# A change to a kernel

A Trainium2 kernel in raw Bass. Each change is traced through the code before it is run; then its result is given, and at the end why.

## The inputs

From the reference program:

~~~python
kernel_name = 'mk_xattn_ffn_d1_seqx_r8_8334b7'
~~~

The reference program's inputs, by name, type and shape:

~~~text
x: float32 [32, 56, 128]
ctx_1024: float32 [32, 1500, 128]
mask_Bx1xSxS2_ik1: int32 [32, 1, 56, 1500]
L0_xattn_Wq: float32 [128, 128]
L0_xattn_bq: float32 [128]
L0_xattn_Wk: float32 [128, 128]
L0_xattn_bk: float32 [128]
L0_xattn_Wv: float32 [128, 128]
L0_xattn_bv: float32 [128]
L0_xattn_Wo: float32 [128, 128]
L0_xattn_bo: float32 [128]
L0_ffn_w1: float32 [512, 128]
L0_ffn_w2: float32 [128, 512]
~~~

## The kernel

This version passes the check below. Parts that the changes do not touch are left out, as marked.

~~~python
from contextlib import ExitStack
import concourse.bass as bass
from concourse import mybir
F32 = mybir.dt.float32
F32R = mybir.dt.float32r
BF16 = mybir.dt.bfloat16
I32 = mybir.dt.int32
ALU = mybir.AluOpType
ACT = mybir.ActivationFunctionType
AX = mybir.AxisListType
B, SQ, D = 32, 56, 128
SK = 1500
H = 16
HD = D // H
FF = 4 * D
KC = 125
NC = SK // KC
SEG = 4 * KC
NSEG = SK // SEG
RT = 4
HT = H // RT
TR = HT * HD
QH = SQ // 2
UC = HT * QH
TC = 2 * UC
ONE = QH
PAIR = 2 * SQ
NW = NC // 2
NV = H // 2
VT = 4 * HD
VH = 2 * HD
NT = B * SQ // PAIR
BIG = float(2 ** 30)
TURN = (0, 1, 2, 0)
MAGIC = 1.5 * 2 ** 23
EPS = 1e-5
RSQRT_BITS = float(0x5F3759DF)
AHEAD = {"T": 2, "K": 2, "F": 2, "V": 1, "M": 1, "R": 1, "D": -1, "sum": 2, "some": 2, "neg": 1, "own": -1}
NGRP = 4
NBANK = 3
OF_PAIR = "OHGUY"
BANKED = "TKFVMRDOHGUYXQZWB"
TAKEN_BY_DVE = "FMRQZWDBOHUY"
COUNT = {"T": 3, "K": 3, "F": 1, "V": 3, "M": 24, "R": 1, "D": 1}
def order(text):
    tokens = []
    for word in text.split():
        kind = word.rstrip("0123456789")
        n = int(word[len(kind):] or 0)
        tokens += [("M", 3 * n + u) for u in range(3)] if kind == "M" else [(kind, n)]
    return tokens
STEADY = order("""
    own s0 T0 T1 D f0 M0 T2 S1 M1 P0 V0 S2 M2 K0 sum S3 M3 M4 some P1 V1 S4 M5 F K1 S5 M6 M7 neg K2 P2 R V2
""")
def with_more(more, ahead=(-1, 0, 1, 2), base=STEADY):
    at = {order(word)[0]: order(text) for word, text in more.items()}
    out = []
    for slot in base:
        if AHEAD.get(slot[0], 0) in ahead:
            out.append(slot)
        out += at.get(slot, [])
    return out
PROJECT = {"S1": "O", "P0": "rows0", "P1": "rows1"}
FEED_FORWARD = {"f0": "H", "S1": "G", "P0": "hid0", "V0": "hid1", "S3": "hid2", "some": "hid3", "P1": "U", "S4": "Y"}
LEAD = "T0 T1 T2 sum " + " ".join(f"M{n}" for n in range(8)) + " neg R some F K0 K1 K2 V0 V1 V2"
PASS = {
    "open": order("T0 T1 T2 X0 Q0 sum some F K0 K1 K2"),
# ... lines 68 to 77 left out
PREVIOUS = {"lead": "open", "first_even": "lead", "first_odd": "first_even", "even": "odd", "odd": "even",
            "last_even": "odd", "last_odd": "last_even", "tail": "last_odd"}
NG = 4
NP = 6
FLAT = {how: [s for s in PASS[how] if s[0] in BANKED] for how in PASS}
def banks(slots):
    bank = {s: (n - len(slots)) % NBANK for n, s in enumerate(slots)}
    return bank
BANK = {how: banks(FLAT[how]) for how in PASS}
def uses(how, bank):
    return sum(b == bank for b in BANK[how].values())
def fills_before(how, i, bank):
    first = sum(uses(h, bank) for h in ("open", "lead", "first_even", "first_odd"))
    body = uses("even", bank) + uses("odd", bank)
    if how in ("even", "odd"):
        return first + (i - 1) * body + (uses("even", bank) if how == "odd" else 0)
    order = ["open", "lead", "first_even", "first_odd", None, "last_even", "last_odd", "tail"]
    return sum((B // 2 - 2) * body if h is None else uses(h, bank) for h in order[:order.index(how)])
def before(how, slot):
    bank, at = BANK[how][slot], FLAT[how].index(slot)
    here = [s for s in FLAT[how][:at] if BANK[how][s] == bank]
    if here:
        return here[-1], 0
    if how == "open":
        return None, 0
    there = PREVIOUS[how]
    return [s for s in FLAT[there] if BANK[there][s] == bank][-1], 1
def xattn_ffn(nc, x, ctx_in, mask, wq, bq, wk, bk, wv, bv, wo, bo, w1, w2, out):
    es = ExitStack()
    with es:
        def sb(name, shape, dt=F32):
            return es.enter_context(nc.sbuf_tensor(name, shape, dt))
        def sem(name):
            return es.enter_context(nc.semaphore(name))
        ident = sb("ident", [128, 128])
        ident_bf = sb("ident_bf", [128, 128], BF16)
        ones_bf = sb("ones_bf", [128, 128], BF16)
        ones_f = sb("ones_f", [128, 128])
        head_of_row = sb("head_of_row", [128, 2, HT, QH])
        own_query = sb("own_query", [128, QH])
        mask_of = sb("mask_of", [128, 2, HT, QH], F32R)
# ... lines 119 to 146 left out
        mask_sb = sb("mask_sb", [128, 2, 2, SK], I32)
        ctx_t = sb("ctx_t", [D, 2, SK])
        keys = sb("keys", [D, 2, SK])
        keys_r = sb("keys_r", [D, 2, SK], F32R)
        masked = sb("masked", [128, 2, 2, SK], F32R)
        vals = sb("vals", [KC, NC, NV, 2, VH])
        qry = sb("qry", [D, 2, TC])
        qry_r = sb("qry_r", [D, 2, TC], F32R)
        shift = sb("shift", [128, 2, 2, UC], F32R)
        mask_sum_junk = sb("mask_sum_junk", [128, 2, SEG], BF16)
        mask_sum = sb("mask_sum", [128, 2])
        some_diag = sb("some_diag", [128, 2, QH], BF16)
        q_flag = sb("q_flag", [D, SQ])
        seg_max = sb("seg_max", [UC, 2, RT, NSEG])
# ... lines 161 to 175 left out
        ps_s = es.enter_context(nc.psum_tensor("ps_s", [128, RT, 512], F32))
        ps_v = es.enter_context(nc.psum_tensor("ps_v", [128, 512], F32))
        ps_p = es.enter_context(nc.psum_tensor("ps_p", [128, NBANK, 512], F32))
# ... lines 179 to 186 left out
        mask_loaded = [sem("mask_loaded0"), sem("mask_loaded1")]
# ... lines 188 to 190 left out
        bank_full = [sem(f"bank_full{k}") for k in range(NBANK)]
        ctx_t_ready = sem("ctx_t_ready")
        keys_ready = sem("keys_ready")
        keys_rounded = sem("keys_rounded")
        vals_ready = sem("vals_ready")
        mask_biased = sem("mask_biased")
        mask_summed = sem("mask_summed")
        some_diag_ready = sem("some_diag_ready")
        q_flag_ready = sem("q_flag_ready")
        qry_ready = sem("qry_ready")
        seg_done = sem("seg_done")
        neg_max_ready = sem("neg_max_ready")
        shift_ready = sem("shift_ready")
        scores_ready = [sem("scores_ready_low"), sem("scores_ready_high")]
# ... lines 205 to 211 left out
        bo_folded = sem("bo_folded")
# ... lines 213 to 223 left out
        bo_added = sem("bo_added")
# ... lines 225 to 234 left out
        def batch(i, off=0):
            return 2 * i + off, i + off // 2, off % 2
        def later(bt, n):
            b, k, p = bt
            return b + n, k + (p + n) // 2, (p + n) % 2
        def wait(e, semaphore, value):
            if not isinstance(value, int) or value > 0:
                e.wait_ge(semaphore, value)
# ... lines 243 to 251 left out
        def pair_of(st):
            return st[1] - 1
        def number(slot, st):
            kind, n = slot
            if kind in AHEAD:
                return (st[0] + AHEAD[kind]) * COUNT[kind] + n + 1
            return pair_of(st) + 1 if kind in OF_PAIR else n + 1
        def wait_bank_free(e, slot, how, st):
            last, ago = before(how, slot)
            if last is not None:
                e.wait_ge(left_bank[last[0]], number(last, later(st, -ago)))
        def wait_bank_full(e, slot, how, st):
            k = BANK[how][slot]
            turn = FLAT[how][:FLAT[how].index(slot) + 1]
            e.wait_ge(bank_full[k], fills_before(how, st[1], k) + sum(BANK[how][s] == k for s in turn))
        def steps(e, step):
            step(batch(0, 0), "first_even")
            step(batch(0, 1), "first_odd")
            with e.Fori(1, B // 2 - 1) as i:
                step(batch(i, 0), "even")
                step(batch(i, 1), "odd")
            step(batch(B // 2 - 1, 0), "last_even")
            step(batch(B // 2 - 1, 1), "last_odd")
        block = es.enter_context(nc.Block())
        @block.sync
        def _(sp):
            def load_mask(e, p, at_mask):
                rows = mask_flat[bass.ds(at_mask, SQ * SK)].rearrange("(m i k) -> i m k", m=2, k=SK)
                for t in range(RT):
                    part, cut = mask_sb[TR * t:TR * t + QH, p], SEG * TURN[t]
                    e.dma_start(part[:, :, 0:SK - cut], rows[:, :, cut:SK]).then_inc(mask_loaded[p], 16)
                    if cut:
                        e.dma_start(part[:, :, SK - cut:SK], rows[:, :, 0:cut]).then_inc(mask_loaded[p], 16)
            def load(bt):
                b, k, p = bt
                at_ctx, at_mask = b * (SK * D), b * (SQ * SK)
                turned, taken = NSEG * (b - 1), NSEG * (b - 1)
                if not isinstance(b, int):
                    at_ctx, at_mask = sp.snap(at_ctx), sp.snap(at_mask)
                    turned, taken = sp.snap(turned), sp.snap(taken)
                wait(sp, ctx_t_ready, turned)
                src = ctx_flat[bass.ds(at_ctx, SK * D)].rearrange("(c k d) -> k c d", k=KC, d=D)
                sp.dma_start(ctx_sb[:, p], src).then_inc(ctx_loaded[p], 16)
                if isinstance(b, int) and b < 2:
                    sp.wait_ge(mask_cleared, b + 1)
                wait(sp, mask_biased, taken)
                if isinstance(b, int) and b == 2:
                    sp.wait_ge(mask_summed, 2)
                load_mask(sp, p, at_mask)
            def store(bt):
                t, rows = pair_of(bt), PAIR * D
                at, added = t * rows, t + 1
                if not isinstance(t, int):
                    at, added = sp.snap(at), sp.snap(added)
                sp.wait_ge(out_ready, added)
                src = x_flat[:, bass.ds(t * D if isinstance(t, int) else sp.snap(t * D), D)]
                sp.dma_start(out_flat[bass.ds(at, rows)].rearrange("(r d) -> r d", d=D), src).then_inc(stored, 16)
            def step(bt):
                b, k, p = bt
                loop = not isinstance(b, int)
                if loop or b + 3 < B:
                    load(later(bt, 3))
                if p == 1 and (loop or b > 1):
                    store(bt)
# ... lines 316 to 332 left out
            for t in range(2):
                for g in range(4):
                    at = VH * (4 * t + g)
                    sp.dma_start(wo_rows[VT * g:VT * g + VH, t, :], wo[at:at + VH, :]).then_inc(wo_rows_loaded, 16)
            step(batch(0, 0))
            step(batch(0, 1))
# ... lines 339 to 343 left out
            store(batch(B // 2, 1))
            sp.wait_ge(stored, 16 * NT)
        N_WQ = 2
        N_WO = 3
        N_WO_ROWS = 8
        N_MASK = RT + sum(c > 0 for c in TURN)
        @block.gpsimd
        def _(pool):
            made = 0
            def put(ins):
                nonlocal made
                made += 1
                ins.then_inc(zeroed, 1)
                pool.wait_ge(zeroed, made)
            put(pool.memset(ident[:], 0.0))
            put(pool.affine_select(out=ident[:], in_=ident[:], compare_op=ALU.not_equal, fill=1.0,
                                   base=0, pattern=[[-1, 128]], channel_multiplier=1))
            put(pool.tensor_copy(ident_bf[:], ident[:]))
            for t in range(RT):
                rows = slice(TR * t, TR * (t + 1))
                put(pool.tensor_copy(own_query[rows], ident[rows, TR * t:TR * t + QH]))
            src = own_query[:].rearrange("p (m a i) -> p m a i", m=1, a=1).to_broadcast([128, 2, HT, QH])
            put(pool.tensor_scalar(mask_of[:], src, -BIG, None, ALU.mult))
            put(pool.memset(ones_f[:], 1.0))
            pool.tensor_copy(ones_bf[:], ones_f[:]).then_inc(consts, 1)
            pool.wait_ge(consts, 1)
            put(pool.memset(head_of_row[:], 1.0))
            for t in range(RT):
# ... lines 372 to 379 left out
            for a in range(2):
                put(pool.tensor_copy(den_of_row[:].rearrange("p (g a r) -> p g a r", g=4, a=2)[:, :, a, :],
                                     ident[:].rearrange("p (g a r) -> p g a r", g=4, a=2)[:, :, 1, :]))
            pool.memset(wo_rows[:], 0.0).then_inc(halves_known, 1)
            def query(bt):
                b, k, p = bt
                pool.wait_ge(q_flag_ready, b + 1)
                for low in range(2):
                    wait(pool, scores_ready[low], 2 * NW * (b - 1))
                src = q_flag[:].rearrange("p (m a i) -> p m a i", m=2, a=1).to_broadcast([D, 2, HT, QH])
                pool.tensor_tensor(qry[:, p].rearrange("p (m a i) -> p m a i", m=2, a=HT), head_of_row[:], src,
                                   ALU.mult).then_inc(qry_ready, 1)
                pool.tensor_tensor(qry_r[:, p].rearrange("p (m a i) -> p m a i", m=2, a=HT), head_of_row[:], src,
                                   ALU.mult).then_inc(qry_ready, 1)
            def round_keys(bt, n):
                b, k, p = bt
                at = slice(n * SEG, (n + 1) * SEG)
                pool.wait_ge(keys_ready, NSEG * b + n + 1)
                pool.tensor_tensor(keys_r[:, p, at], keys[:, p, at], ones_f[:, 0:1].to_broadcast([D, SEG]),
                                   ALU.mult).then_inc(keys_rounded, 1)
            def find_masked(bt):
                b, k, p = bt
                for n in range(NSEG):
                    at = slice(n * SEG, (n + 1) * SEG)
                    if isinstance(b, int) and n == 0:
                        pool.wait_ge(mask_loaded[p], 16 * N_MASK * (k + 1))
                    pool.tensor_scalar(masked[:, p, :, at], mask_sb[:, p, :, at], 0.0, None, ALU.is_equal)\
                        .then_inc(mask_biased, 1)
            def step(bt):
                round_keys(bt, 0)
                round_keys(bt, 1)
                query(bt)
                find_masked(bt)
                round_keys(bt, 2)
            find_masked(batch(0, 0))
            query(batch(0, 0))
            for n in range(NSEG):
                round_keys(batch(0, 0), n)
            step(batch(0, 1))
            step(batch(0, 2))
            pool.wait_ge(xn_ready, NGRP)
            pool.wait_ge(bo_folded, 1)
            bo_b = bo_sb[:].rearrange("p (a d) -> p a d", a=1).to_broadcast([PAIR, NT, D])
            pool.tensor_tensor(x_rows[:], x_rows[:], bo_b, ALU.add).then_inc(bo_added, 1)
            pool.wait_ge(bo_added, 1)
            step(batch(0, 3))
            with pool.Fori(2, B // 2) as i:
# ... lines 427 to 429 left out
        def _(act):
            act.dma_start(ctx_sb[:, 0], ctx_flat[0:SK * D].rearrange("(c k d) -> k c d", k=KC, d=D))\
                .then_inc(ctx_loaded[0], 16)
            act.dma_start(wk_sb[:], wk).then_inc(wk_loaded, 16)
            act.dma_start(bk_sb[:], bk.rearrange("(p a) -> p a", a=1)).then_inc(wk_loaded, 16)
            def sum_mask(bt):
                b, k, p = bt
                act.wait_ge(mask_loaded[p], 16 * N_MASK * (k + 1))
                wait(act, some_diag_ready, b)
                for m in range(2):
                    act.activation(mask_sum_junk[:, m], mask_sb[:, p, m, 0:SEG], ACT.Abs,
                                   accum_out=mask_sum[:, m:m + 1]).then_inc(mask_summed, 1)
            def take(slot, how, st):
                kind, n = slot
                b, k, p = later(st, AHEAD.get(kind, 0))
                if kind not in "TKVXG":
                    return
                bank = ps_p[:, BANK[how][slot], :]
                wait_bank_full(act, slot, how, st)
                if kind == "T":
                    act.activation(ctx_t[:, p, n * SEG:(n + 1) * SEG], bank[:, 0:SEG], ACT.Copy)\
                        .then_inc(ctx_t_ready, 1)
                elif kind == "X":
                    if n >= 2:
                        act.wait_ge(q_copied, n - 1)
                    act.activation(xnt[:, n % 2, :], bank[:, 0:4 * PAIR], ACT.Copy).then_inc(xn_copied, 1)
                elif kind == "G":
                    act.activation(gelu, bank[0:PAIR, :], ACT.Gelu, scale=row_stat[:, 13:14]).then_inc(gelu_done, 1)
                elif kind == "K":
                    for low in range(2):
                        wait(act, scores_ready[low], 2 * (NW * (b - 2) + 2 * (n + 1)))
                    act.activation(keys[:, p, n * SEG:(n + 1) * SEG], bank[:, 0:SEG], ACT.Identity,
                                   bias=bk_sb[:, 0:1]).then_inc(keys_ready, 1)
                else:
                    wait(act, pv_done, NSEG * (b - 1) + n + 1)
                    act.activation(vals[:, 4 * n:4 * n + 4, :, 0, :].rearrange("p c v r -> p (c v) r"),
                                   bank[0:KC, :].rearrange("p (v r) -> p v r", r=VH), ACT.Copy)\
                        .then_inc(vals_ready, 1)
            def exps(bt, n):
                b, k, p = bt
                wait(act, pv_done, NSEG * b + (2 * n + 1 - NP) // NG + 1)
                at = 2 * n % NP
                for low in range(2):
                    act.wait_ge(scores_ready[low], 2 * (NW * b + n + 1))
                    src = ps_s[0:KC, 2 * low:2 * low + 2, 0:2 * TC].rearrange("p t (j x) -> p t j x", j=2)
                    dst = probs[:, at:at + 2, 2 * low:2 * low + 2, :].rearrange("p j t x -> p t j x")
                    act.activation(dst, src, ACT.Exp).then_inc(exp_done, 1)
            def sum_weights():
                act.wait_ge(ff_loaded, 32)
                act.activation(wtern[:, 0, :], w1_sb[:].rearrange("p a i -> p (a i)"), ACT.Abs,
                               accum_out=wsum[:, 0:1]).then_inc(wsum_ready, 1)
                act.activation(wtern[:, 1, :], w2_sb[:], ACT.Abs, accum_out=wsum[:, 1:2]).then_inc(wsum_ready, 1)
            def step(bt, how):
                for slot in PASS[how]:
                    kind, n = slot
                    if kind in ("S", "f"):
                        exps(bt, n)
                    elif kind == "sum":
                        sum_mask(later(bt, 2))
                    elif kind == "abs":
                        sum_weights()
                    elif kind in BANKED:
                        take(slot, how, bt)
# ... lines 493 to 498 left out
        def _(pe):
            pe.wait_ge(consts, 1)
            def fill(slot, how, st):
# ... lines 502 to 536 left out
                if kind == "K":
                    pe.wait_ge(ctx_t_ready, NSEG * b + n + 1)
                if kind == "F":
                    pe.wait_ge(some_diag_ready, b + 1)
                if kind == "R":
# ... lines 542 to 557 left out
                elif kind == "R":
# ... lines 559 to 589 left out
                else:
                    for a in range(FF // D):
                        mm = pe.matmul(bank[0:PAIR, 0:D], hid_t[:, a, :], w2t[:, a, :],
                                       start=(a == 0), stop=(a == FF // D - 1))
                mm.then_inc(bank_full[BANK[how][slot]], 1)
            def maxima(how, st, units):
                b, k, p = later(st, AHEAD["M"])
                if units[0] == 0:
                    pe.wait_ge(qry_ready, 2 * (b + 1))
                for s in range(NSEG):
                    if 2 * RT * s in units:
                        pe.wait_ge(keys_rounded, NSEG * b + s + 1)
                        pe.wait_ge(mask_biased, NSEG * (b + 1))
                for n in units:
                    wait_bank_free(pe, ("M", n), how, st)
                for first in (True, False):
                    for n in units:
                        (s, m), t = divmod(n // RT, 2), n % RT
                        bank = ps_p[0:UC, BANK[how]["M", n], 0:SEG]
                        rows = slice(TR * t, TR * (t + 1)) if first else slice(TR * t, TR * t + QH)
                        if first:
                            pe.matmul(bank, qry_r[rows, p, UC * m:UC * (m + 1)],
                                      keys_r[rows, p, s * SEG:(s + 1) * SEG], start=True, stop=False)
                        else:
                            at = (s - TURN[t]) % NSEG * SEG
                            pe.matmul(bank, mask_of[rows, m].rearrange("p a i -> p (a i)"),
                                      masked[rows, p, m, at:at + SEG], start=False, stop=True)\
                                .then_inc(bank_full[BANK[how]["M", n]], 1)
            def open_scores(bt, n):
                b, k, p = bt
                wait(pe, exp_done, 2 * (NW * b + n))
                for j in range(2):
                    for t in range(RT):
                        rows, at = slice(TR * t, TR * (t + 1)), (2 * n + j) * KC
                        pe.matmul(ps_s[0:KC, t, TC * j:TC * (j + 1)], keys[rows, p, at:at + KC], qry[rows, p, :],
                                  start=(j == 0), stop=False, skip_group_check=True)
            def close_scores(bt, n):
                b, k, p = bt
                if n == 0:
                    pe.wait_ge(shift_ready, b + 1)
                for j in range(2):
                    for m in range(2):
                        for t in range(RT):
                            rows, at = slice(TR * t, TR * t + ONE + 1), ((2 * n + j) * KC - TURN[t] * SEG) % SK
                            mm = pe.matmul(ps_s[0:KC, t, TC * j + UC * m:TC * j + UC * (m + 1)],
                                           masked[rows, p, m, at:at + KC], shift[rows, p, m, :],
                                           start=False, stop=(j == 1 and m == 1), skip_group_check=True)
                            if j == 1 and m == 1:
                                mm.then_inc(scores_ready[t // 2], 1)
            def values(bt, n):
                b, k, p = bt
                if n == 0:
                    wait(pe, pv_taken, b)
                pe.wait_ge(vals_ready, NSEG * b + n + 1)
                pe.wait_ge(exp_done, 2 * NW * b + NG * (n + 1))
                for c in range(NG * n, NG * (n + 1)):
                    for t in range(NV):
                        r, col = 32 * (t % 4), PAIR * (t // 4)
                        src = probs[:, c % NP, t // 2].rearrange("p (m x) -> p m x", m=2)
                        src = src[:, :, SQ * (t % 2):SQ * (t % 2 + 1)]
                        mm = pe.matmul(ps_v[r:r + VT, col:col + PAIR].rearrange("p (m x) -> p m x", m=2), vals[:, c, t].rearrange("p a r -> p (a r)"), src,
                                       start=(c == 0 and t < 4), stop=(c == NC - 1), skip_group_check=True)
                mm.then_inc(pv_done, 1)
            def step(bt, how):
                for slot in PASS[how]:
                    kind, n = slot
                    if kind == "S":
                        open_scores(bt, n)
                        close_scores(bt, n)
                    elif kind == "s":
                        open_scores(bt, n)
                    elif kind == "f":
                        close_scores(bt, n)
                    elif kind == "M":
                        if n % 3 == 0:
                            maxima(how, bt, range(n, n + 3))
                    elif kind == "P":
                        values(bt, n)
                    elif kind in BANKED:
                        fill(slot, how, bt)
# ... lines 670 to 674 left out
        def _(dve):
            def chain(semaphore, passed):
                count = 0
                def link(*linked):
                    nonlocal count
                    for ins in linked:
                        ins.then_inc(semaphore, 1)
                    count += len(linked)
                    dve.wait_ge(semaphore, passed + count)
                return link
# ... lines 685 to 699 left out
            def norm_group(g):
                dve.wait_ge(x_loaded[min(g, 1)], 16)
                if g > 1:
                    dve.wait_ge(xn_copied, g - 1)
                statistics(chain(group_step, 20 * g), x_rows[:, 4 * g:4 * g + 4, :], xn_stat[:], 4)
                for r in range(4):
                    ins = dve.tensor_scalar(xn[:, g % 2, r, :], x_rows[:, 4 * g + r, :], xn_stat[:, 6, r:r + 1],
                                            xn_stat[:, 11, r:r + 1], ALU.subtract, ALU.mult)
                ins.then_inc(xn_ready, 1)
            def quantise_rows(st, part):
                t = pair_of(st)
                rs = row_stat[:].rearrange("p (s a) -> p s a", a=1)
                if isinstance(t, int):
                    src = x_rows[:, t:t + 1, :]
                else:
                    src = x_flat[:, bass.ds(t * D, D)].rearrange("p (t d) -> p t d", t=1)
                if part == 0:
                    dve.wait_ge(x1_ready, t + 1)
                    dve.memset(row_stat[:, 12:13], 0.0)
                    statistics(chain(row_step, 20 * t), src, rs, 1, room=row_stat[:, 12:13])
                    return
                link = chain(row_step, 20 * t + 14)
                link(dve.tensor_scalar(row_n[:, 0, :], src[:, 0, :], row_stat[:, 6:7], row_stat[:, 11:12],
                                       ALU.subtract, ALU.mult))
                link(dve.tensor_reduce(row_stat[:, 12:13], row_n[:, 0, :], AX.X, ALU.max, apply_absolute_value=True))
                link(dve.tensor_scalar(row_stat[:, 12:13], row_stat[:, 12:13], EPS, None, ALU.max))
                dve.tensor_scalar(row_stat[:, 13:14], row_stat[:, 12:13], wscale[0:PAIR, 0:1], 1.0 / 127.0,
                                  ALU.mult, ALU.mult)
                link(dve.reciprocal(row_stat[:, 14:15], row_stat[:, 12:13]))
                link(dve.tensor_scalar(row_stat[:, 15:16], row_stat[:, 14:15], 127.0, None, ALU.mult))
                link(dve.tensor_scalar(row_scaled[:], row_n[:, 0, :], row_stat[:, 15:16], None, ALU.mult))
                dve.tensor_scalar(row_q[:], row_scaled[:], MAGIC, MAGIC, ALU.add, ALU.subtract)\
                    .then_inc(row_q_ready, 1)
            hid_done = 0
            def quantise_hidden(st, part):
# ... lines 735 to 739 left out
                def link(ins):
                    nonlocal hid_done
                    hid_done += 1
                    ins.then_inc(hid_step, 1)
                    dve.wait_ge(hid_step, 5 * t + hid_done)
# ... lines 745 to 754 left out
                else:
                    dve.tensor_scalar(hid_q[:], hid_scaled, MAGIC, None, ALU.subtract).then_inc(hid_q_ready, 1)
            def find_some(bt):
                b, k, p = bt
                dve.wait_ge(mask_summed, 2 * (b + 1))
                for m in range(2):
                    ins = dve.tensor_scalar(some_diag[:, m, :], own_query[:], mask_sum[:, m:m + 1], 0.5,
                                            ALU.mult, ALU.is_gt)
                ins.then_inc(some_diag_ready, 1)
            def take(slot, how, st):
                kind, n = slot
# ... lines 766 to 768 left out
                if kind == "F":
                    wait_bank_full(dve, slot, how, st)
                    wait(dve, qry_ready, 2 * b)
                    dve.scalar_tensor_tensor(out=q_flag[:], in0=bank[:, 0:SQ], scalar=1.0,
                                             in1=q_all[:, bass.ds(b * SQ, SQ)], op0=ALU.min, op1=ALU.mult)\
                        .then_inc(q_flag_ready, 1)
                elif kind == "M":
                    (s, m), t = divmod(n // RT, 2), n % RT
                    wait_bank_full(dve, slot, how, st)
                    dve.tensor_reduce(seg_max[:, m, t, s:s + 1], bank[0:UC, 0:SEG], AX.X, ALU.max)\
                        .then_inc(seg_done, 1)
                elif kind == "R":
                    wait_bank_full(dve, slot, how, st)
                    for low in range(2):
                        wait(dve, scores_ready[low], 2 * NW * (b - 1))
                    dve.tensor_tensor(shift[:, p].rearrange("p m x -> p (m x)"), bank[:, 0:TC],
                                      mask_of[:].rearrange("p m a i -> p (m a i)").bitcast(F32), ALU.add)\
                        .then_inc(shift_ready, 1)
                elif kind == "Q":
                    wait_bank_full(dve, slot, how, st)
                    dve.tensor_scalar(q_all[:, n * 4 * PAIR:(n + 1) * 4 * PAIR], bank[:, 0:4 * PAIR],
                                      bq_sb[:, 0:1], float(HD) ** -0.5, ALU.add, ALU.mult).then_inc(q_copied, 1)
                elif kind == "Z":
                    wait_bank_full(dve, slot, how, st)
# ... lines 793 to 839 left out
            def turn_max(bt):
                b, k, p = bt
                dve.wait_ge(seg_done, COUNT["M"] * (b + 1))
                dve.tensor_reduce(neg_max[:, :, :, ONE], seg_max[:], AX.X, ALU.max, negate=True).then_inc(neg_max_ready, 1)
            def own_values(bt):
                b, k, p = bt
                half = [ps_v[:, 0:2 * PAIR].rearrange("p (t m j i) -> p t m j i", t=2, m=2, j=2)[:, :, :, j, :] for j in range(2)]
                own = pv_own[:].rearrange("p t (m i) -> p t m i", m=2)
                dve.wait_ge(pv_done, NSEG * (b + 1))
                wait(dve, attn_ready, b)
                dve.tensor_scalar(own, half[0], own_half[:, 0:1], None, ALU.mult).then_inc(pv_half, 1)
                dve.wait_ge(pv_half, b + 1)
                dve.scalar_tensor_tensor(out=own, in0=half[1], scalar=own_half[:, 1:2], in1=own,
                                         op0=ALU.mult, op1=ALU.add).then_inc(pv_taken, 1)
            def step(st, how):
                for slot in PASS[how]:
                    kind, n = slot
                    if kind == "own":
                        own_values(later(st, -1))
                    elif kind == "some":
                        find_some(later(st, 2))
                    elif kind == "neg":
                        turn_max(later(st, 1))
                    elif kind == "rows":
                        quantise_rows(st, n)
                    elif kind == "hid":
                        quantise_hidden(st, n)
                    elif kind == "norm":
                        norm_group(n)
                    elif kind in TAKEN_BY_DVE:
                        take(slot, how, st)
            for p in range(2):
                dve.memset(mask_sb[:, p], 0).then_inc(mask_cleared, 1)
            dve.memset(neg_max[:], 0.0)
            norm_group(0)
# ... lines 875 to 888 left out
_INS = ["x", "ctx_1024", "mask_Bx1xSxS2_ik1", "L0_xattn_Wq", "L0_xattn_bq", "L0_xattn_Wk", "L0_xattn_bk",
        "L0_xattn_Wv", "L0_xattn_bv", "L0_xattn_Wo", "L0_xattn_bo", "L0_ffn_w1", "L0_ffn_w2"]
_OUTS = [((B, SQ, D), "float32")]
def kernel(**inputs):
# ... lines 893 to 898 left out
    for name in _INS:
        a = _np.ascontiguousarray(inputs[name])
        arrays[f"in_{name}_dram"] = a
        args.append(nc.dram_tensor(f"in_{name}_dram", a.shape, _mybir.dt.from_np(a.dtype), kind="ExternalInput").ap())
    for i, (shape, dtype) in enumerate(_OUTS):
        dt = _mybir.dt.from_np(_np.dtype(dtype))
        args.append(nc.dram_tensor(f"out_{i}_dram", shape, dt, kind="ExternalOutput").ap())
# ... lines 906 to 910 left out
~~~

## The check

Each version is built for the chip and then run in the instruction-level simulator with its race detector on. The run must end, and the outputs must be finite and agree with the reference within bounds. A version can fail by a data race, a semaphore race, a deadlock, NaN or inf, wrong values, a read of memory that it has not written, or a refusal by the build. The simulator fills memory that was never written with NaN and refuses most reads of bytes that still belong to an earlier tile.

## Change 1, to the kernel above

~~~diff
--- before.py
+++ after.py
@@ -24,6 +24,7 @@
 UC = HT * QH
 TC = 2 * UC
 ONE = QH
+HR = 64
 PAIR = 2 * SQ
 NW = NC // 2
 NV = H // 2
@@ -31,11 +32,10 @@
 VH = 2 * HD
 NT = B * SQ // PAIR
 BIG = float(2 ** 30)
-TURN = (0, 1, 2, 0)
 MAGIC = 1.5 * 2 ** 23
 EPS = 1e-5
 RSQRT_BITS = float(0x5F3759DF)
-AHEAD = {"T": 2, "K": 2, "F": 2, "V": 1, "M": 1, "R": 1, "D": -1, "sum": 2, "some": 2, "neg": 1, "own": -1}
+AHEAD = {"T": 2, "K": 2, "F": 2, "V": 1, "M": 1, "R": 1, "D": -1, "sum": 2, "some": 2, "neg": 1, "own": -1, "bias": 2}
 NGRP = 4
 NBANK = 3
 OF_PAIR = "OHGUY"
@@ -46,11 +46,11 @@
     tokens = []
     for word in text.split():
         kind = word.rstrip("0123456789")
-        n = int(word[len(kind):] or 0)
-        tokens += [("M", 3 * n + u) for u in range(3)] if kind == "M" else [(kind, n)]
+        tokens.append((kind, int(word[len(kind):] or 0)))
     return tokens
 STEADY = order("""
-    own s0 T0 T1 D f0 M0 T2 S1 M1 P0 V0 S2 M2 K0 sum S3 M3 M4 some P1 V1 S4 M5 F K1 S5 M6 M7 neg K2 P2 R V2
+    own s0 T0 M0 T1 M1 D f0 M2 T2 M3 S1 M4 M5 P0 V0 M6 S2 M7 K0 M8 sum M9 S3 M10 some M11 P1 M12 V1 M13 S4
+    M14 F M15 K1 M16 M17 S5 M18 M19 M20 K2 M21 M22 M23 neg bias P2 R V2
 """)
 def with_more(more, ahead=(-1, 0, 1, 2), base=STEADY):
     at = {order(word)[0]: order(text) for word, text in more.items()}
@@ -62,9 +62,9 @@
     return out
 PROJECT = {"S1": "O", "P0": "rows0", "P1": "rows1"}
 FEED_FORWARD = {"f0": "H", "S1": "G", "P0": "hid0", "V0": "hid1", "S3": "hid2", "some": "hid3", "P1": "U", "S4": "Y"}
-LEAD = "T0 T1 T2 sum " + " ".join(f"M{n}" for n in range(8)) + " neg R some F K0 K1 K2 V0 V1 V2"
+LEAD = "T0 T1 T2 sum " + " ".join(f"M{n}" for n in range(24)) + " neg R some F K0 K1 K2 V0 V1 V2 bias"
 PASS = {
-    "open": order("T0 T1 T2 X0 Q0 sum some F K0 K1 K2"),
+    "open": order("T0 T1 T2 X0 Q0 sum some F K0 K1 K2 bias"),
     "lead": order(LEAD),
     "first_even": with_more({"s0": "norm1", "S1": "X1 norm2", "S2": "Q1", "S3": "abs", "S4": "B", "K1": "X2", "S5": "Q2",
                              "V2": "Z"}, ahead=(0, 1, 2)),
@@ -114,8 +114,9 @@
         ones_bf = sb("ones_bf", [128, 128], BF16)
         ones_f = sb("ones_f", [128, 128])
         head_of_row = sb("head_of_row", [128, 2, HT, QH])
-        own_query = sb("own_query", [128, QH])
-        mask_of = sb("mask_of", [128, 2, HT, QH], F32R)
+        own_row = sb("own_row", [128, QH])
+        own_query = sb("own_query", [128, 2, QH])
+        mask_of = sb("mask_of", [128, 2, HT, QH])
         wq_sb = sb("wq_sb", [D, D])
         bq_sb = sb("bq_sb", [D, 1])
         wk_sb = sb("wk_sb", [D, D])
@@ -147,14 +148,14 @@
         mask_sb = sb("mask_sb", [128, 2, 2, SK], I32)
         ctx_t = sb("ctx_t", [D, 2, SK])
         keys = sb("keys", [D, 2, SK])
-        keys_r = sb("keys_r", [D, 2, SK], F32R)
-        masked = sb("masked", [128, 2, 2, SK], F32R)
+        keys_mask = sb("keys_mask", [128, 2, 2, SK], F32R)
+        rest_mask = sb("rest_mask", [128, 2, SK], F32R)
         vals = sb("vals", [KC, NC, NV, 2, VH])
         qry = sb("qry", [D, 2, TC])
-        qry_r = sb("qry_r", [D, 2, TC], F32R)
+        qry_mask = sb("qry_mask", [128, 2, 2, 2 * TC], F32R)
         shift = sb("shift", [128, 2, 2, UC], F32R)
-        mask_sum_junk = sb("mask_sum_junk", [128, 2, SEG], BF16)
-        mask_sum = sb("mask_sum", [128, 2])
+        mask_sum_junk = sb("mask_sum_junk", [128, SK], BF16)
+        mask_sum = sb("mask_sum", [128, 1])
         some_diag = sb("some_diag", [128, 2, QH], BF16)
         q_flag = sb("q_flag", [D, SQ])
         seg_max = sb("seg_max", [UC, 2, RT, NSEG])
@@ -194,10 +195,12 @@
         keys_rounded = sem("keys_rounded")
         vals_ready = sem("vals_ready")
         mask_biased = sem("mask_biased")
+        rest_masked = sem("rest_masked")
         mask_summed = sem("mask_summed")
         some_diag_ready = sem("some_diag_ready")
         q_flag_ready = sem("q_flag_ready")
         qry_ready = sem("qry_ready")
+        qry_mask_ready = sem("qry_mask_ready")
         seg_done = sem("seg_done")
         neg_max_ready = sem("neg_max_ready")
         shift_ready = sem("shift_ready")
@@ -278,25 +281,28 @@
             def load_mask(e, p, at_mask):
                 rows = mask_flat[bass.ds(at_mask, SQ * SK)].rearrange("(m i k) -> i m k", m=2, k=SK)
                 for t in range(RT):
-                    part, cut = mask_sb[TR * t:TR * t + QH, p], SEG * TURN[t]
-                    e.dma_start(part[:, :, 0:SK - cut], rows[:, :, cut:SK]).then_inc(mask_loaded[p], 16)
-                    if cut:
-                        e.dma_start(part[:, :, SK - cut:SK], rows[:, :, 0:cut]).then_inc(mask_loaded[p], 16)
+                    part = mask_sb[TR * t:TR * t + QH, p]
+                    if t % 2 == 0:
+                        e.dma_start(part, rows).then_inc(mask_loaded[p], 16)
+                    else:
+                        for slot in range(2):
+                            e.dma_start(part[:, slot], rows[:, 1 - slot]).then_inc(mask_loaded[p], 16)
             def load(bt):
                 b, k, p = bt
                 at_ctx, at_mask = b * (SK * D), b * (SQ * SK)
-                turned, taken = NSEG * (b - 1), NSEG * (b - 1)
+                turned, taken, passed = NSEG * (b - 1), 2 * (b - 1), b - 1
                 if not isinstance(b, int):
                     at_ctx, at_mask = sp.snap(at_ctx), sp.snap(at_mask)
-                    turned, taken = sp.snap(turned), sp.snap(taken)
+                    turned, taken, passed = sp.snap(turned), sp.snap(taken), sp.snap(passed)
                 wait(sp, ctx_t_ready, turned)
                 src = ctx_flat[bass.ds(at_ctx, SK * D)].rearrange("(c k d) -> k c d", k=KC, d=D)
                 sp.dma_start(ctx_sb[:, p], src).then_inc(ctx_loaded[p], 16)
                 if isinstance(b, int) and b < 2:
                     sp.wait_ge(mask_cleared, b + 1)
                 wait(sp, mask_biased, taken)
+                wait(sp, rest_masked, passed)
                 if isinstance(b, int) and b == 2:
-                    sp.wait_ge(mask_summed, 2)
+                    sp.wait_ge(mask_summed, 1)
                 load_mask(sp, p, at_mask)
             def store(bt):
                 t, rows = pair_of(bt), PAIR * D
@@ -346,7 +352,7 @@
         N_WQ = 2
         N_WO = 3
         N_WO_ROWS = 8
-        N_MASK = RT + sum(c > 0 for c in TURN)
+        N_MASK = RT + RT // 2
         @block.gpsimd
         def _(pool):
             made = 0
@@ -359,10 +365,12 @@
             put(pool.affine_select(out=ident[:], in_=ident[:], compare_op=ALU.not_equal, fill=1.0,
                                    base=0, pattern=[[-1, 128]], channel_multiplier=1))
             put(pool.tensor_copy(ident_bf[:], ident[:]))
+            put(pool.memset(own_query[:], 0.0))
             for t in range(RT):
                 rows = slice(TR * t, TR * (t + 1))
-                put(pool.tensor_copy(own_query[rows], ident[rows, TR * t:TR * t + QH]))
-            src = own_query[:].rearrange("p (m a i) -> p m a i", m=1, a=1).to_broadcast([128, 2, HT, QH])
+                put(pool.tensor_copy(own_row[rows], ident[rows, TR * t:TR * t + QH]))
+                put(pool.tensor_copy(own_query[rows, t % 2], own_row[rows]))
+            src = own_row[:].rearrange("p (m a i) -> p m a i", m=1, a=1).to_broadcast([128, 2, HT, QH])
             put(pool.tensor_scalar(mask_of[:], src, -BIG, None, ALU.mult))
             put(pool.memset(ones_f[:], 1.0))
             pool.tensor_copy(ones_bf[:], ones_f[:]).then_inc(consts, 1)
@@ -381,40 +389,60 @@
                 put(pool.tensor_copy(den_of_row[:].rearrange("p (g a r) -> p g a r", g=4, a=2)[:, :, a, :],
                                      ident[:].rearrange("p (g a r) -> p g a r", g=4, a=2)[:, :, 1, :]))
             pool.memset(wo_rows[:], 0.0).then_inc(halves_known, 1)
+            put(pool.memset(qry_mask[:].bitcast(F32), 0.0))
+            src = own_query[:].rearrange("p m (a i) -> p m a i", a=1).to_broadcast([128, 2, HT, QH])
+            for p in range(2):
+                for h in range(2):
+                    rows = slice(HR * (1 - h), HR * (2 - h))
+                    for a in range(2):
+                        dst = qry_mask[rows, p, h, TC * a:TC * (a + 1)].rearrange("p (m a i) -> p m a i", m=2, a=HT)
+                        put(pool.tensor_tensor(dst, src[rows], mask_of[rows], ALU.mult))
+            def spread(part, rows):
+                src = q_flag[rows].rearrange("p (m a i) -> p m a i", m=2, a=1).to_broadcast([rows.stop - rows.start, 2, HT, QH])
+                return pool.tensor_tensor(part.rearrange("p (m a i) -> p m a i", m=2, a=HT), head_of_row[rows], src,
+                                          ALU.mult)
+            def query_of_maxima(bt):
+                b, k, p = bt
+                wait(pool, keys_rounded, 2 * NSEG * b)
+                pool.wait_ge(q_flag_ready, b + 1)
+                wait(pool, seg_done, COUNT["M"] * (b - 1))
+                for t in range(RT):
+                    if t:
+                        pool.wait_ge(qry_mask_ready, RT * b + t)
+                    rows = slice(TR * t, TR * (t + 1))
+                    spread(qry_mask[rows, p, t // 2, TC * (t % 2):TC * (t % 2 + 1)], rows).then_inc(qry_mask_ready, 1)
             def query(bt):
                 b, k, p = bt
-                pool.wait_ge(q_flag_ready, b + 1)
+                pool.wait_ge(keys_rounded, 2 * (NSEG * b + 2))
                 for low in range(2):
                     wait(pool, scores_ready[low], 2 * NW * (b - 1))
-                src = q_flag[:].rearrange("p (m a i) -> p m a i", m=2, a=1).to_broadcast([D, 2, HT, QH])
-                pool.tensor_tensor(qry[:, p].rearrange("p (m a i) -> p m a i", m=2, a=HT), head_of_row[:], src,
-                                   ALU.mult).then_inc(qry_ready, 1)
-                pool.tensor_tensor(qry_r[:, p].rearrange("p (m a i) -> p m a i", m=2, a=HT), head_of_row[:], src,
-                                   ALU.mult).then_inc(qry_ready, 1)
+                spread(qry[:, p], slice(0, D)).then_inc(qry_ready, 1)
             def round_keys(bt, n):
                 b, k, p = bt
                 at = slice(n * SEG, (n + 1) * SEG)
                 pool.wait_ge(keys_ready, NSEG * b + n + 1)
-                pool.tensor_tensor(keys_r[:, p, at], keys[:, p, at], ones_f[:, 0:1].to_broadcast([D, SEG]),
-                                   ALU.mult).then_inc(keys_rounded, 1)
-            def find_masked(bt):
-                b, k, p = bt
-                for n in range(NSEG):
-                    at = slice(n * SEG, (n + 1) * SEG)
-                    if isinstance(b, int) and n == 0:
-                        pool.wait_ge(mask_loaded[p], 16 * N_MASK * (k + 1))
-                    pool.tensor_scalar(masked[:, p, :, at], mask_sb[:, p, :, at], 0.0, None, ALU.is_equal)\
-                        .then_inc(mask_biased, 1)
+                if n == 0:
+                    pool.wait_ge(qry_mask_ready, RT * (b + 1))
+                if n == 2:
+                    pool.wait_ge(rest_masked, b + 1)
+                for h in range(2):
+                    if h or n == 1:
+                        pool.wait_ge(keys_rounded, 2 * (NSEG * b + n) + h)
+                    rows = slice(HR * h, HR * (h + 1))
+                    pool.tensor_tensor(keys_mask[rows, p, h, at], keys[rows, p, at],
+                                       ones_f[rows, 0:1].to_broadcast([HR, SEG]), ALU.mult).then_inc(keys_rounded, 1)
+            def find_rest(bt):
+                b, k, p = bt
+                pool.tensor_scalar(rest_mask[:, p, :], mask_sb[:, p, 1, :], 0.0, None, ALU.is_equal)\
+                    .then_inc(rest_masked, 1)
             def step(bt):
+                query_of_maxima(bt)
                 round_keys(bt, 0)
                 round_keys(bt, 1)
                 query(bt)
-                find_masked(bt)
+                find_rest(bt)
                 round_keys(bt, 2)
-            find_masked(batch(0, 0))
-            query(batch(0, 0))
-            for n in range(NSEG):
-                round_keys(batch(0, 0), n)
+            step(batch(0, 0))
             step(batch(0, 1))
             step(batch(0, 2))
             pool.wait_ge(xn_ready, NGRP)
@@ -436,9 +464,7 @@
                 b, k, p = bt
                 act.wait_ge(mask_loaded[p], 16 * N_MASK * (k + 1))
                 wait(act, some_diag_ready, b)
-                for m in range(2):
-                    act.activation(mask_sum_junk[:, m], mask_sb[:, p, m, 0:SEG], ACT.Abs,
-                                   accum_out=mask_sum[:, m:m + 1]).then_inc(mask_summed, 1)
+                act.activation(mask_sum_junk[:], mask_sb[:, p, 0, :], ACT.Abs, accum_out=mask_sum[:]).then_inc(mask_summed, 1)
             def take(slot, how, st):
                 kind, n = slot
                 b, k, p = later(st, AHEAD.get(kind, 0))
@@ -538,6 +564,11 @@
                     pe.wait_ge(ctx_t_ready, NSEG * b + n + 1)
                 if kind == "F":
                     pe.wait_ge(some_diag_ready, b + 1)
+                if kind == "M" and n == 0:
+                    pe.wait_ge(qry_mask_ready, RT * (b + 1))
+                    pe.wait_ge(mask_biased, 2 * (b + 1))
+                if kind == "M" and n % (2 * RT) == 0:
+                    pe.wait_ge(keys_rounded, 2 * (NSEG * b + n // (2 * RT) + 1))
                 if kind == "R":
                     pe.wait_ge(neg_max_ready, b + 1)
                 wait_bank_free(pe, slot, how, st)
@@ -555,6 +586,10 @@
                 elif kind == "F":
                     mm = pe.matmul(bank[:, 0:SQ], ones_bf[:], some_diag[:].rearrange("p m i -> p (m i)"),
                                    start=True, stop=True)
+                elif kind == "M":
+                    s, u = divmod(n, 2 * RT)
+                    mm = pe.matmul(bank[0:UC, 0:SEG], qry_mask[:, p, u // RT, UC * (u % RT):UC * (u % RT + 1)],
+                                   keys_mask[:, p, u // RT, s * SEG:(s + 1) * SEG], start=True, stop=True)
                 elif kind == "R":
                     for m in range(2):
                         mm = pe.transpose(bank[:, m * UC:(m + 1) * UC], neg_max[:, m].rearrange("p t r -> p (t r)"),
@@ -592,32 +627,11 @@
                         mm = pe.matmul(bank[0:PAIR, 0:D], hid_t[:, a, :], w2t[:, a, :],
                                        start=(a == 0), stop=(a == FF // D - 1))
                 mm.then_inc(bank_full[BANK[how][slot]], 1)
-            def maxima(how, st, units):
-                b, k, p = later(st, AHEAD["M"])
-                if units[0] == 0:
-                    pe.wait_ge(qry_ready, 2 * (b + 1))
-                for s in range(NSEG):
-                    if 2 * RT * s in units:
-                        pe.wait_ge(keys_rounded, NSEG * b + s + 1)
-                        pe.wait_ge(mask_biased, NSEG * (b + 1))
-                for n in units:
-                    wait_bank_free(pe, ("M", n), how, st)
-                for first in (True, False):
-                    for n in units:
-                        (s, m), t = divmod(n // RT, 2), n % RT
-                        bank = ps_p[0:UC, BANK[how]["M", n], 0:SEG]
-                        rows = slice(TR * t, TR * (t + 1)) if first else slice(TR * t, TR * t + QH)
-                        if first:
-                            pe.matmul(bank, qry_r[rows, p, UC * m:UC * (m + 1)],
-                                      keys_r[rows, p, s * SEG:(s + 1) * SEG], start=True, stop=False)
-                        else:
-                            at = (s - TURN[t]) % NSEG * SEG
-                            pe.matmul(bank, mask_of[rows, m].rearrange("p a i -> p (a i)"),
-                                      masked[rows, p, m, at:at + SEG], start=False, stop=True)\
-                                .then_inc(bank_full[BANK[how]["M", n]], 1)
             def open_scores(bt, n):
                 b, k, p = bt
                 wait(pe, exp_done, 2 * (NW * b + n))
+                if n == 0:
+                    pe.wait_ge(qry_ready, b + 1)
                 for j in range(2):
                     for t in range(RT):
                         rows, at = slice(TR * t, TR * (t + 1)), (2 * n + j) * KC
@@ -627,12 +641,15 @@
                 b, k, p = bt
                 if n == 0:
                     pe.wait_ge(shift_ready, b + 1)
+                    pe.wait_ge(rest_masked, b + 1)
                 for j in range(2):
                     for m in range(2):
                         for t in range(RT):
-                            rows, at = slice(TR * t, TR * t + ONE + 1), ((2 * n + j) * KC - TURN[t] * SEG) % SK
+                            rows, at = slice(TR * t, TR * t + ONE + 1), (2 * n + j) * KC
+                            slot = (t + m) % 2
+                            src = rest_mask[rows, p] if slot else keys_mask[rows, p, 1 - t // 2]
                             mm = pe.matmul(ps_s[0:KC, t, TC * j + UC * m:TC * j + UC * (m + 1)],
-                                           masked[rows, p, m, at:at + KC], shift[rows, p, m, :],
+                                           src[:, at:at + KC], shift[rows, p, slot, :],
                                            start=False, stop=(j == 1 and m == 1), skip_group_check=True)
                             if j == 1 and m == 1:
                                 mm.then_inc(scores_ready[t // 2], 1)
@@ -660,9 +677,6 @@
                         open_scores(bt, n)
                     elif kind == "f":
                         close_scores(bt, n)
-                    elif kind == "M":
-                        if n % 3 == 0:
-                            maxima(how, bt, range(n, n + 3))
                     elif kind == "P":
                         values(bt, n)
                     elif kind in BANKED:
@@ -756,11 +770,18 @@
                     dve.tensor_scalar(hid_q[:], hid_scaled, MAGIC, None, ALU.subtract).then_inc(hid_q_ready, 1)
             def find_some(bt):
                 b, k, p = bt
-                dve.wait_ge(mask_summed, 2 * (b + 1))
-                for m in range(2):
-                    ins = dve.tensor_scalar(some_diag[:, m, :], own_query[:], mask_sum[:, m:m + 1], 0.5,
-                                            ALU.mult, ALU.is_gt)
+                dve.wait_ge(mask_summed, b + 1)
+                ins = dve.tensor_scalar(some_diag[:], own_query[:], mask_sum[:, 0:1], 0.5, ALU.mult, ALU.is_gt)
                 ins.then_inc(some_diag_ready, 1)
+            def bias_mask(bt):
+                b, k, p = bt
+                dve.wait_ge(mask_loaded[p], 16 * N_MASK * (k + 1))
+                for low in range(2):
+                    wait(dve, scores_ready[low], 2 * NW * (b - 1))
+                for h in range(2):
+                    rows = slice(HR * (1 - h), HR * (2 - h))
+                    dve.tensor_scalar(keys_mask[rows, p, h, :], mask_sb[rows, p, 0, :], 0.0, None, ALU.is_equal)\
+                        .then_inc(mask_biased, 1)
             def take(slot, how, st):
                 kind, n = slot
                 b, k, p = later(st, AHEAD.get(kind, 0))
@@ -768,21 +789,23 @@
                 bank = ps_p[:, BANK[how][slot], :]
                 if kind == "F":
                     wait_bank_full(dve, slot, how, st)
-                    wait(dve, qry_ready, 2 * b)
+                    wait(dve, qry_ready, b)
+                    wait(dve, qry_mask_ready, RT * b)
                     dve.scalar_tensor_tensor(out=q_flag[:], in0=bank[:, 0:SQ], scalar=1.0,
                                              in1=q_all[:, bass.ds(b * SQ, SQ)], op0=ALU.min, op1=ALU.mult)\
                         .then_inc(q_flag_ready, 1)
                 elif kind == "M":
-                    (s, m), t = divmod(n // RT, 2), n % RT
-                    wait_bank_full(dve, slot, how, st)
-                    dve.tensor_reduce(seg_max[:, m, t, s:s + 1], bank[0:UC, 0:SEG], AX.X, ALU.max)\
+                    s, u = divmod(n, 2 * RT)
+                    t, m = divmod(u, 2)
+                    wait_bank_full(dve, slot, how, st)
+                    dve.tensor_reduce(seg_max[:, (t + m) % 2, t, s:s + 1], bank[0:UC, 0:SEG], AX.X, ALU.max)\
                         .then_inc(seg_done, 1)
                 elif kind == "R":
                     wait_bank_full(dve, slot, how, st)
                     for low in range(2):
                         wait(dve, scores_ready[low], 2 * NW * (b - 1))
                     dve.tensor_tensor(shift[:, p].rearrange("p m x -> p (m x)"), bank[:, 0:TC],
-                                      mask_of[:].rearrange("p m a i -> p (m a i)").bitcast(F32), ALU.add)\
+                                      mask_of[:].rearrange("p m a i -> p (m a i)"), ALU.add)\
                         .then_inc(shift_ready, 1)
                 elif kind == "Q":
                     wait_bank_full(dve, slot, how, st)
@@ -860,6 +883,8 @@
                         find_some(later(st, 2))
                     elif kind == "neg":
                         turn_max(later(st, 1))
+                    elif kind == "bias":
+                        bias_mask(later(st, 2))
                     elif kind == "rows":
                         quantise_rows(st, n)
                     elif kind == "hid":
~~~

### Trace

1. Hunks in order.
- Constants: `HR = 64` added, `TURN` removed, `AHEAD["bias"] = 2`; `M` slots become 24 single tokens; `bias` joins STEADY, LEAD, open.
- Buffers: `own_row`, `own_query` [128,2,28], `mask_of` now F32; `keys_mask`, `rest_mask`, `qry_mask` (F32R) replace `keys_r`, `masked`, `qry_r`; `mask_sum` [128,1]. Semaphores `rest_masked`, `qry_mask_ready`.
- SP: `load_mask` swaps slots for odd t; `taken = 2*(b-1)`; waits on `rest_masked`, `mask_summed` 1; `N_MASK = 6`.
- Pool: init of `own_query`, `qry_mask`; `query_of_maxima`, new `round_keys`, `find_rest`; `find_masked` removed.
- ACT: `sum_mask` is one activation over slot 0.
- PE: `M` moves into `fill`; `maxima` removed; `open_scores` waits on `qry_ready`; `close_scores` reads `rest_mask`/`keys_mask`.
- DVE: `find_some`, `bias_mask`, `F` waits, `seg_max` index, `R`.
Partly left out: fill, kernel, quantise_hidden, statistics, take, PASS and the Pool loop tail.

2. Counts. `load_mask` issues 1+2+1+2 = 6 DMAs, equal to `N_MASK`. Per batch: `mask_biased` 2, `rest_masked` 1, `keys_rounded` 6, `qry_mask_ready` 4, `qry_ready` 1, `mask_summed` 1. For b=0, `M0` waits for 4, 2 and `keys_rounded` 2; `M8` for 4, `M16` for 6. For b=31, `M16` waits for 192 = 6·32. The waits agree with the totals.

3. First writes. `qry_mask` is memset, then the mask rows are written under `put`. `keys_mask[:, p, h]`: rows 64h..64h+63 come from `round_keys`, the other 64 from `bias_mask`, so all 128 rows are written before `M0`. `own_row` is fully written over four t. Space: 36000 bytes of F32R key and mask tiles before, 24000+12000 after; other growth is a few KiB, so no sum is formed.

4. Does the new `M` matmul give scores plus mask bias? For u=0 (h=0, t=0, m=0): columns 0..111, rows 0..31 hold queries, rows 32..63 zeros, rows 64..127 hold `own_query*mask_of`. Rows 64..91 (t=2, even) are nonzero for m=0, and their slot 0 holds half 0; rows 96..123 (t=3) are nonzero for m=1, slot 0 holding half 1. For u=7 (h=1, t=3, m=1): rows 32..59 supply half 1. `seg_max` slot `(t+m)%2` matches `shift[rows, p, slot]`; in `close_scores`, t=1, m=0 gives slot 1, and `rest_mask` rows 32.. hold half 0; t=2, m=0 reads `keys_mask[.., 0]`, whose rows 64..127 are mask. The indexing agrees, and each `M` writes its own bank with `start=True, stop=True`.

5. Can the start hang? Pool `step(0)` needs `q_flag_ready` 1 (`F`, open pass), `keys_ready` (`K0..K2`, open), its own counts; `query` waits for `keys_rounded` 4 after two rounds. `bias` for batch 0 ends the open pass, ahead of `M0` in lead. In steady state `F` for b+2 needs `qry_ready` b+2, given by `query(b+1)`, which needs scores of batch b-1 and `K0`,`K1` of b+1 from the previous pass. `bias(b+2)` needs `scores_ready` 12(b+1): batch b's `S5`, placed before `bias`. `load(b)` waits for `rest_masked` b-1, from `step(b-2)`, which does not need load b. No cycle shows.

6. Removed with `find_masked`: `pool.wait_ge(mask_loaded[p], 16 * N_MASK * (k + 1))`. `find_rest` reads `mask_sb[:, p, 1, :]` with no such wait. Is the load ordered otherwise? Pool waited on `q_flag_ready` b+1; `F` follows `bank_full`, which follows `some_diag_ready` b+1, `mask_summed` b+1, and ACT's `wait_ge(mask_loaded[p], 96*(k+1))`. That chain closes it for every b.

7. Reuse of `mask_sb[:, p]`. For b=2: waits on `mask_biased` 2, `rest_masked` 1, `mask_summed` 1 cover all three readers of batch 0. For b=3 and later, ACT's read is covered through `rest_masked` b-1, which follows the chain of step 6 for batch b-2. The reload is ordered.

8. Overwrites of parity p against batch b-2 readers.
- `query_of_maxima(b)` waits on `seg_done` 24(b-1): all `M` of b-2 are done. This also covers `round_keys` against those matmuls.
- `find_rest(b)` follows `query(b)`, which waited on `scores_ready` 12(b-1), covering `close_scores(b-2)`.
- `bias_mask(b)` waits on the same counts; `M` of b-2 precede it through DVE's own `bank_full` waits.
- `round_keys(b,0)` runs before that scores wait, but writes rows 64h.. of half h, while `close_scores` reads rows t//2 of half `1 - t//2`: different partitions or columns.
- `q_flag`: `F` waits on `qry_ready` b and `qry_mask_ready` 4b, both readers.
- `mask_sum`/junk: `some_diag_ready` b stays.
All are closed by printed waits.

9. Semaphore order. Pool now runs partial-partition instructions. The Trainium skill, "GPSIMD Engine Reference", states that consecutive Pool instructions are not a barrier between cores. `qry_mask_ready` is chained by `wait_ge(qry_mask_ready, RT*b+t)`; `keys_rounded` by `if h or n == 1`. For n=2, h=0, `query` has waited for 6b+4; for n=0, `query_of_maxima` waited for 6b. Every increment is chained. `mask_biased` rises twice on DVE, but its waits are all even totals, so both increments are needed. `rest_masked` b+1 is awaited before `round_keys(b,2)`.

10. Is the pair in `bias_mask` a hang risk? The Trainium skill, "VectorE: DVE Perf Modes", names two SBUF inputs in different quadrants; these have one input. Pool's two-input instructions use the same `rows` on all operands.

11. Operand legality. `pool.memset(qry_mask[:].bitcast(F32), 0.0)` writes an F32R tensor through an F32 view, and those zeros (rows 32..63, columns 0..223 of h=0, for example) are read by the float32r `M` matmul unchanged. In the printed passing code every F32R matmul operand (`keys_r`, `qry_r`, `masked`, `mask_of`, `shift`) is written by a compute instruction with an F32R output, even by a multiply with ones in `round_keys`, and `bitcast(F32)` appears only on a read. That suggests a producer must round to F32R. Whether the build enforces this on a memset the Trainium skill does not say, so the suspicion stays open but strong. DVE writing F32R from I32 input in `bias_mask` is new to that engine; `shift` shows DVE writes F32R. `mask_sum_junk` of 1500 elements is under ScalarE's 64K limit.

12. Values: `sum_mask` now sums only slot 0 over all 1500 keys; rows of t=0,2 give half 0, t=1,3 half 1, and `own_query[rows, t%2]` routes them to the matching column. The ones matmul sums two rows, clipped by `min` 1.0. The flag is right.

13. Weighing. Data races, counts and indices close in steps 2 to 9; the riskiest access, `find_rest` reading `mask_sb`, is closed by `pool.wait_ge(q_flag_ready, b + 1)`. The one open item is the F32 memset feeding a float32r matmul. If it is a fault, it is met at build, before any run, on every schedule. Given how consistently the passing code rounds every F32R operand, the forecast is a refusal by the build, with a pass as the next likeliest.

Verdict before the run: the build refuses it (chance of passing: 40 in 100).

### Result

The version failed with a data race.

~~~text
RaceCondition: Serialization hazard (Pool instruction with Q7 core 0 reading SBUF partitions 64-79 then Pool instruction with Q7 core 4 reading SBUF partitions 64-79): the earlier instruction is Pool instruction #80 and engine Pool is only synchronized with Pool instructions through #79 when the current instruction issues; two Q7 cores both reading, or both writing, the same 16 SBUF partitions at the same time can corrupt data and hang the Pool engine (seen on trn2 hardware). Make the Pool engine wait for the earlier instruction's completion before it issues the current one.
Earlier instruction:
I-379 :  PL TensorTensor wait:S[keys_rounded]>=17 out=[dt.float32r@keys_mask_set+386500:[[6000, 64], [1, 500]]] in=[dt.float32@keys_set+193000:[[3000, 64], [1, 500]], dt.float32@ones_f_set+8192:[[128, 64], [0, 500]]] op=AluOpType.mult  update:S[keys_rounded]++1
Current instruction:
I-382 :  PL TensorTensor wait:S[bo_folded]>=1 out=[dt.float32@x_rows_set:[[2048, 112], [1, 2048]]] in=[dt.float32@x_rows_set:[[2048, 112], [1, 2048]], dt.float32@bo_sb_set:[[128, 112], [0, 16], [1, 128]]] op=AluOpType.add  update:S[bo_added]++1
~~~

## Trying a fix

The message pairs Pool instruction #80, the h=1 half of `round_keys(batch(0, 2), 2)`, with the `x_rows` addition. The first starts at partition 64, so Q7 core 0 reads partitions 64-79; the second starts at 0, so core 4 reads them. `keys_rounded` stands at 12 after two batches and 16 after two rounds of batch 2. Instruction #80 waits for 17 and raises it to 18. The addition waits only on `xn_ready` and `bo_folded`, and Pool is synchronized through #79. Splitting `round_keys` by `HR` set this off; before, it started at partition 0. Pool must wait for 18 ahead of the addition. Waiting there leaves `round_keys` alone; every printed `step` already begins with `wait(pool, keys_rounded, 2 * NSEG * b)`, and `bo_added` closes the other side.

~~~diff
--- before.py
+++ after.py
@@ -448,4 +448,5 @@
             pool.wait_ge(xn_ready, NGRP)
             pool.wait_ge(bo_folded, 1)
+            pool.wait_ge(keys_rounded, 2 * NSEG * 3)
             bo_b = bo_sb[:].rearrange("p (a d) -> p a d", a=1).to_broadcast([PAIR, NT, D])
             pool.tensor_tensor(x_rows[:], x_rows[:], bo_b, ALU.add).then_inc(bo_added, 1)
~~~

The count 2 * 3 * 3 = 18 is reached only when instruction #80 completes, and its own inputs were awaited before it issued, so the new wait cannot deadlock. Inside `step`, each partial-partition instruction is followed by a wait on its count before the core mapping changes. No space is added. The remaining risk is a second fault later in the run, in the loop or in the values, that the early stop hid. Chance of passing: 83 in 100.

The patched version passed the check.

The run confirms that waiting for 18 removes the hazard and that no further fault shows in the check; the patched version was not run on a chip. The patch cures the fault with a real completion wait and gives up only the overlap of the `x_rows` addition with the end of the last `round_keys`. For batch 0 the `wait` call at the head of `step` emits nothing, since it skips the value 0; earlier `put` waits cover that start. No other printed place needs mending.

## Why change 1 failed

The deciding rule comes from the message: two Q7 cores must not both read, or both write, the same 16 partitions at once. In the earlier kernel `round_keys` started at partition 0, like the addition. The cores are counted from the start partition, so the same core served each partition in both. The Trainium skill, "GPSIMD Engine Reference", agrees that consecutive Pool instructions are no barrier. The message reports corruption and hangs seen on trn2.

The trace in hindsight. No step visited the `x_rows` add, the printed Pool neighbour of the last `round_keys` in `step(batch(0, 2))`. Step 9 cited the right warning and found, truly for the increments, that "Every increment is chained", but it treated the new waits as serving only semaphore order. It did not ask whether each change of start partition follows a completion wait. Inside `step` each does: `query` waits for 6b+4, and `round_keys` waits on `qry_mask_ready` and `rest_masked`. After the third step the add comes next, outside that pattern. Step 13's "Data races, counts and indices close" was therefore false.

Step 11 inferred a build rule from a habit of the passing code: "That suggests a producer must round to F32R." The patched version keeps `pool.memset(qry_mask[:].bitcast(F32), 0.0)`, so the build and the simulator accept it; that settles nothing about the chip.

To carry over. When a change moves the start partition of a Pool compute instruction, list the Pool compute instructions before and after it, unchanged lines between helper calls included. Where two of them give the same partitions to different cores, and both read or both write those partitions, check that Pool waits for the earlier one's completion before it issues the later one, even if the tensors differ. The wait may be on the earlier instruction's own count or on a count that can only follow its completion.
